# A change to a kernel

A Trainium2 kernel in raw Bass. Each change is traced through the code before it is run; then its result is given, and at the end why.

## The inputs

From the reference program:

~~~python
kernel_name = 'mk_cond_seq_d4_seqx_r4_11be6b'
~~~

The reference program's inputs, by name, type and shape:

~~~text
x: float32 [16, 256, 288]
cond_1152: float32 [16, 288]
L0_cond_P: float32 [288, 64]
L0_cond_W: float32 [2016, 288]
L0_cond_b: float32 [2016]
L1_cond_W_qkv: float32 [288, 864]
L1_cond_b_qkv: float32 [864]
L1_cond_W_proj: float32 [288, 288]
L1_cond_b_proj: float32 [288]
L1_cond_W_fc1: float32 [288, 1152]
L1_cond_b_fc1: float32 [1152]
L1_cond_W_fc2: float32 [1152, 288]
L1_cond_b_fc2: float32 [288]
L1_cond_W_ada: float32 [288, 1728]
L1_cond_b_ada: float32 [1728]
L2_cond_qkv_w: float32 [288, 864]
L2_cond_qkv_b: float32 [864]
L2_cond_out_w: float32 [288, 288]
L2_cond_out_b: float32 [288]
L2_cond_w1: float32 [288, 1152]
L2_cond_b1: float32 [1152]
L2_cond_w2: float32 [1152, 288]
L2_cond_b2: float32 [288]
L2_cond_ada_w: float32 [288, 1728]
L2_cond_ada_b: float32 [1728]
L3_cond_w_qkv: float32 [288, 864]
L3_cond_b_qkv: float32 [864]
L3_cond_w_proj: float32 [288, 288]
L3_cond_b_proj: float32 [288]
L3_cond_w_fc1: float32 [288, 1152]
L3_cond_b_fc1: float32 [1152]
L3_cond_w_fc2: float32 [1152, 288]
L3_cond_b_fc2: float32 [288]
L3_cond_w_ada: float32 [288, 1728]
L3_cond_b_ada: float32 [1728]
~~~

## The kernel

This version passes the check below. Parts that the changes do not touch are left out, as marked.

~~~python
from contextlib import ExitStack
import concourse.bass as bass
from concourse import mybir
F32 = mybir.dt.float32
F32R = mybir.dt.float32r
ALU = mybir.AluOpType
ACT = mybir.ActivationFunctionType
AX = mybir.AxisListType
P = 128
B, T, C = 16, 256, 288
R = 64
L = 3
H = 16
HD = C // H
KC, NCH = 96, 3
FF = 4 * C
# ... lines 17 to 21 left out
STACK_LOW = slice(R, KC + 1)
# ... lines 23 to 25 left out
NG = H // 4
NF = FF // P
# ... lines 28 to 30 left out
IN_COLS = V_START + C
# ... lines 32 to 34 left out
def rotation_setup(nc, dram, keep):
    mods, u_twice, g_rot = keep["mods"], keep["u_twice"], keep["g_rot"]
    ident = keep["ident"]
    with ExitStack() as ctx:
        def sb(name, shape, dt=F32):
            return ctx.enter_context(nc.sbuf_tensor(name, shape, dt))
        def sem(name):
            return ctx.enter_context(nc.semaphore(name))
        cond = sb("cond", [KC, NCH, B])
        silu_c = sb("silu_c", [KC + 1, NCH, B])
        w_ada = sb("w_ada", [KC + 1, L, NCH, ADA])
        gates = sb("gates", [B, L, 2 * C])
        w_rot = sb("w_rot", [KC + 1, NCH, R * R])
# ... lines 48 to 60 left out
        p_nat = sb("p_nat", [KC, NCH, R])
# ... lines 62 to 81 left out
        s_wada = [sem(f"s_wada{l}") for l in range(L)]
        s_bada = [sem(f"s_bada{l}") for l in range(L)]
# ... lines 84 to 137 left out
        def _(sp):
# ... lines 139 to 144 left out
            for n in range(4):
                part = slice(n * 1024, (n + 1) * 1024)
                sp.dma_start(w_rot[0:KC, :, part], dram["w_rot"][0:KC, :, part]).then_inc(s_wrot[n], 16)
            sp.dma_start(w_rot[KC:KC + 1, NCH - 1, :], dram["w_rot"][KC:KC + 1, NCH - 1, :]).then_inc(s_brot, 16)
            for l in range(L):
                sp.dma_start(w_ada[0:KC, l, :, :], dram["w_ada"][l, 0:KC]).then_inc(s_wada[l], 16)
                sp.dma_start(w_ada[KC:KC + 1, l, NCH - 1, :], dram["w_ada"][l, KC:KC + 1, NCH - 1, :])\
# ... lines 152 to 158 left out
            sp.wait_ge(s_gates, 2 * L)
# ... lines 160 to 162 left out
        def _(act):
# ... lines 164 to 189 left out
            for _ in elimination(act, step, skew=skew):
                pass
        @block.tensor
        def _(pe):
            mm = nc.tensor.matmul
            pe.wait_ge(s_p, 32)
            for c in range(NCH):
                last = mm(ps_a[0:R, 0, 0:R], p_nat[:, c, :], p_nat[:, c, :], start=c == 0, stop=c == NCH - 1)
# ... lines 198 to 216 left out
            def skew(n, parity):
                pe.wait_ge(s_rot_out, n + 1)
                for c in range(NCH):
                    k = KC + (c == NCH - 1)
                    last = mm(ps_b[0:B, parity, :], silu_c[0:k, c, :], w_rot[0:k, c, bass.ds(n * 512, 512)],
                              start=c == 0, stop=c == NCH - 1)
# ... lines 223 to 230 left out
            def modulation(l, outputs):
# ... lines 232 to 237 left out
                for n in outputs:
                    src, width = n // 3 * MOD_WIDTH + n % 3 * P, (P, P, KC)[n % 3]
                    for c in range(NCH):
                        k = KC + (c == NCH - 1)
                        mm(ada_ps[0:width, 0, n * B:(n + 1) * B], w_ada[0:k, l, c, src:src + width],
                           silu_c[0:k, c, :], start=c == 0, stop=c == NCH - 1)
            def gate_rows(l):
                for n in range(2):
                    src = GATE_START + n * C
                    for c in range(NCH):
                        k = KC + (c == NCH - 1)
                        last = mm(ada_ps[0:B, n, 192:192 + C], silu_c[0:k, c, :], w_ada[0:k, l, c, src:src + C],
                                  start=c == 0, stop=c == NCH - 1)
# ... lines 251 to 278 left out
            for c in range(NCH):
# ... lines 280 to 289 left out
        def _(dve):
# ... lines 291 to 318 left out
            def top_steps(j, parity):
# ... lines 320 to 328 left out
                V.tensor_scalar(c[5], c[3], norm, alpha, ALU.subtract, ALU.subtract).then_inc(s_top, 1)
                V.tensor_scalar(beta, c[3], norm, None, ALU.subtract).then_inc(s_top, 1)
# ... lines 331 to 350 left out
            for _ in gram_steps(0, 0):
                pass
            def square(r, n):
                dve.wait_ge(s_sq_ps, NPAIR * r + n + 1)
                for m, part in ((e_mat, slice(0, P)), (f_mat, slice(P, 2 * P))):
# ... lines 356 to 360 left out
            def modulation_out(l):
                dve.wait_ge(s_ada_ps, l + 1)
                out = ada_ps[:, 0, 0:12 * B].rearrange("p (k c b) -> p k c b", c=3, b=B)
                here = slice(l * B, (l + 1) * B)
                for rows, c in ((slice(0, P), slice(0, 2)), (slice(0, KC), slice(2, 3))):
                    for k in range(2):
                        V.tensor_copy(mods[rows, k, c, here], out[rows, k, c, :]).then_inc(s_ada_out, 1)
                    for k in range(2, 4):
                        V.tensor_scalar(mods[rows, k, c, here], out[rows, k, c, :], 1.0, None,
# ... lines 370 to 375 left out
            for half in range(2):
                h = slice(half * R, (half + 1) * R)
# ... lines 378 to 406 left out
            scaled_sum(f_mat, even[:, :, :], 0.5, blocks(ps_a), ALU.subtract).then_inc(s_sq, 2 * NPAIR)
# ... lines 408 to 424 left out
            u_ps = ps_a[0:KC, 0, 0:NCH * R].rearrange("p (c r) -> p c r", r=R)
# ... lines 426 to 431 left out
def apply_rotation(nc, dram, keep):
    ident, u_twice, g_rot = keep["ident"], keep["u_twice"], keep["g_rot"]
    with ExitStack() as ctx:
        def sb(name, shape, dt=F32):
            return ctx.enter_context(nc.sbuf_tensor(name, shape, dt))
        def sem(name):
            return ctx.enter_context(nc.semaphore(name))
        AHEAD = 4
        x_in = sb("r_x", [P, AHEAD, 2, C])
        x_t = sb("r_xt", [KC, 2, NCH, T])
# ... lines 442 to 465 left out
        def follows(m, k, n):
            return not isinstance(m, int) or AHEAD * m + k + n < B
        @block.sync
        def _(sp):
# ... lines 470 to 481 left out
        def _(act):
# ... lines 483 to 505 left out
        def _(pe):
            pe.sem_inc(s_d_ps, PRE_D)
            def transposes(m, k, ahead):
                slot, turn = (k + ahead) % AHEAD, (k + ahead) // AHEAD
                pe.wait_ge(s_x[slot], 16 * (m + turn) + 16)
                for c in range(NCH):
# ... lines 512 to 516 left out
            def into_subspace(i, k):
                pe.wait_ge(s_xt, 2 * i + 2)
                for c in range(NCH):
                    last = nc.tensor.matmul(z_ps[:, k % 2, 0:T], u_twice[:, c, :], x_t[:, k % 2, c, :],
                                            start=c == 0, stop=c == NCH - 1)
# ... lines 522 to 542 left out
        def _(dve):
# ... lines 544 to 559 left out
def layers(nc, dram, keep):
    dram["sum_scratch"] = nc.dram_tensor("sum_scratch", (4, 2 * 512), F32, kind="Internal").ap()
    ident, mods = keep["ident"], keep["mods"]
    with ExitStack() as ctx:
        def sb(name, shape, dt=F32):
            return ctx.enter_context(nc.sbuf_tensor(name, shape, dt))
        def sem(name):
            return ctx.enter_context(nc.semaphore(name))
        SLOTS = 3
        w_in = [sb(f"w_in{i}", [P, 3 - i, IN_COLS], F32R) for i in range(2)]
        w_out = [sb(f"w_out{i}", [P, NG, C], F32R) for i in range(2)]
        w_up = [sb(f"w_up{i}", [P, 3 - i, FF], F32R) for i in range(2)]
        w_down = [sb(f"w_down{i}", [P, NF, C], F32R) for i in range(2)]
        b_down = sb("b_down", [P, C], F32R)
        staging = sb("staging", [P, SLOTS, 3 * C])
# ... lines 575 to 593 left out
        k_stack = sb("k_stack", [P, H // 2, 2, T], F32R)
        v_sb = sb("v_sb", [P, 2, H, 32])
# ... lines 596 to 605 left out
        scores = [ctx.enter_context(nc.psum_tensor(f"scores{i}", [P, 2, 2, T], F32)) for i in range(2)]
        pv_ps = ctx.enter_context(nc.psum_tensor("pv_ps", [P, 512], F32))
        mlp2_ps = ctx.enter_context(nc.psum_tensor("mlp2_ps", [P, 512], F32))
        att_ps = ctx.enter_context(nc.psum_tensor("att_ps", [P, 512], F32))
        mlp_ps = ctx.enter_context(nc.psum_tensor("mlp_ps", [P, 512], F32))
        qk_bank = (att_ps, mlp_ps, att_ps)
        token_bank = (mlp_ps, mlp2_ps)
        up_bank = (mlp_ps, mlp2_ps)
        s_init = sem("s_init")
        s_kinit = sem("s_kinit")
        s_half = sem("s_half")
        s_stage = [sem(f"s_stage{n}") for n in range(SLOTS)]
        s_w_high = sem("s_w_high")
        s_w_low = sem("s_w_low")
        s_xin = sem("s_xin")
        s_xmid = sem("s_xmid")
        s_gate_a = sem("s_gate_a")
        s_gate_f = sem("s_gate_f")
        s_stats = [sem("s_stats_a"), sem("s_stats_m")]
        s_var = [sem("s_var_a"), sem("s_var_m")]
        s_rstd = [sem("s_rstd_a"), sem("s_rstd_m")]
        s_pow = [sem("s_pow_a"), sem("s_pow_m")]
        s_xhat_a = sem("s_xhat_a")
        s_xhat_m = sem("s_xhat_m")
        s_tr_a = sem("s_tr_a")
        s_tr_m = sem("s_tr_m")
        s_h_a = sem("s_h_a")
        s_h_m = sem("s_h_m")
# ... lines 634 to 642 left out
        s_v_ps = sem("s_v_ps")
# ... lines 644 to 667 left out
        s_down = sem("s_down")
# ... lines 669 to 674 left out
        PRE_EXP, PRE_PV, G_PRE, PRE2, PRE = 2, 2, 2, 2, 1
# ... lines 676 to 678 left out
        def piece(name, high, low, low_rows, view, rows, cols):
            return dict(name=name, high=high, low=low, low_rows=low_rows, view=view, rows=rows, cols=cols)
        def chunks(name, pair, c, cols):
            if c < 2:
                return piece(name, pair[0][:, c, cols], pair[1][:, c, cols], slice(0, P), (slice(0, P), c, cols), P,
                             cols.stop - cols.start)
            stack = pair[0][0:STACK, 2, cols]
            return piece(name, stack, stack, STACK_LOW, (slice(0, STACK), 2, cols), STACK, cols.stop - cols.start)
        def groups(name, pair, n, size):
            g = slice(size * n, size * n + size)
            return piece(name, pair[0][:, g, :], pair[1][:, g, :], slice(0, P), (slice(0, P), g, slice(0, C)), P, size * C)
        pieces = [chunks("w_in", w_in, c, slice(0, IN_COLS)) for c in range(NCH)]
# ... lines 691 to 697 stand in the diff
        NP = len(pieces)
        OF = {name: range(a, b) for name, a, b in (("w_in", 0, 3), ("w_out", 3, 5), ("w_up", 5, 11), ("w_down", 11, 15))}
        def staged(n):
            p = pieces[n]
            part = staging[0:p["rows"], n % SLOTS, 0:p["cols"]]
            return part.rearrange("p (a c) -> p a c", c=C) if p["name"] in ("w_out", "w_down") else part
        def qkv_order(tile, rows_as_given):
            qk_part = tile[:, 0:2 * C if rows_as_given else V_START]
            if rows_as_given:
                pairs = qk_part.rearrange("p (b c) -> p b c", c=PAIR)
                return [pairs[:, 0:5, :], pairs[:, 8:13, :], pairs[:, 5:7, :], pairs[:, 13:16, :],
                        pairs[:, 7, :].rearrange("p (a c) -> p a c", c=HD), tile[:, 2 * C:3 * C]]
            tiles = qk_part.rearrange("p (m c) -> p m c", c=QK_ROWS)
            return [tiles[:, 0:5, 0:PAIR], tiles[:, 0:5, PAIR:2 * PAIR], tiles[:, 0:2, 2 * PAIR:3 * PAIR],
                    tiles[:, 2:5, 2 * PAIR:3 * PAIR], tiles[:, 0:2, 3 * PAIR:QK_ROWS], tile[:, V_START:IN_COLS]]
        def conversion(n, rows):
            p = pieces[n]
            if p["name"] != "w_in":
                return [(p["high"][rows], p["low"][rows], staged(n)[rows])]
            return list(zip(qkv_order(p["high"][rows], False), qkv_order(p["low"][rows], False),
                            qkv_order(staged(n)[rows], True)))
        def whole_run(engine, prologue, half_step, epilogue):
            prologue()
            half_step(0, 0)
            with engine.Fori(0, L - 1) as l:
# ... lines 723 to 728 left out
            half_step(L - 1, 1)
            with engine.Fori(2, B - 2) as b:
                half_step(L - 1, b)
            half_step(L - 1, B - 2)
            half_step(L - 1, B - 1)
            epilogue()
        def neighbours(l, b):
            start = isinstance(l, int) and isinstance(b, int) and l == 0 and b == 0
            final = isinstance(l, int) and isinstance(b, int) and l == L - 1
            return not start, not (final and b >= B - 1), not (final and b >= B - 2)
        def at(b, n):
            return isinstance(b, int) and b == n
        @block.sync
        def _(sp):
# ... lines 743 to 754 left out
            def into_stack(j, part, src, rows, units, signal):
                sp.dma_start(q_stack[PAIR * j:PAIR * j + PAIR, units, :].bitcast(F32),
                             qk[part][rows, src, :].bitcast(F32)).then_inc(signal, 16)
            def head_into_stack(j, par, part, src, row, units, signal, key=True):
                dest = slice(PAIR * j + HD * par, PAIR * j + HD * par + HD)
                stack = k_stack[dest, units, par, :] if key else q_stack[dest, units, :]
                sp.dma_start(stack.bitcast(F32), qk[part][row:row + HD, src, :].bitcast(F32)).then_inc(signal, 16)
            Q_PARTS, K_PARTS = (0, 1, 0), (0, 0, 1)
            def stacks(it, first=False):
# ... lines 764 to 766 left out
                for j in range(3):
                    into_stack(j, Q_PARTS[j], slice(0, 5), slice(0, PAIR), slice(0, 5), s_stack_a)
                for j in range(3):
                    for par in range(2):
                        head_into_stack(j, par, K_PARTS[j], slice(0, 5), PAIR + HD * par, slice(0, 5), s_stack_a)
                hold(s_st, 8 * it + PRE)
                for j in range(3):
                    into_stack(j, Q_PARTS[j], slice(0, 2), slice(2 * PAIR, 3 * PAIR), slice(5, 7), s_stack_b)
                    for par in range(2):
                        head_into_stack(j, par, Q_PARTS[j], slice(par, par + 1), 3 * PAIR, slice(7, 8), s_stack_b, key=False)
                for j in range(3):
                    for par in range(2):
                        head_into_stack(j, par, K_PARTS[j], slice(2, 5), 2 * PAIR + HD * par, slice(5, 8), s_stack_b)
# ... lines 780 to 788 left out
            def gate(it, tile, which, signal, free, count):
                hold(free, count)
                row = gate_rows[bass.ds(it, 1), which * C:(which + 1) * C]
                sp.dma_start(tile[:, :], row.rearrange("a c -> (a c)").partition_broadcast(P)).then_inc(signal, 16)
            def prologue():
                load_x_in(1, 1)
                sp.wait_ge(s_kinit, 5)
                stacks(0, first=True)
                negated_maxima(0)
            def half_step(l, b):
                it = l * B + b
                before, after, after_next = neighbours(l, b)
# ... lines 801 to 803 left out
                if after_next:
                    load_x_in(it + 2, (b + 2) % B if isinstance(b, int) else b + 2)
# ... lines 806 to 810 left out
                if before:
                    store(it - 1, (b - 1) % B if isinstance(b, int) else b - 1)
            def epilogue():
                store(L * B - 1, B - 1)
            whole_run(sp, prologue, half_step, epilogue)
            sp.wait_ge(s_x_st, 16 * B * (L + 1))
        @block.gpsimd
        def _(pool):
            tt = nc.gpsimd.tensor_tensor
# ... lines 820 to 825 left out
            def inverse_deviation(order, it):
# ... lines 827 to 830 left out
                tt(rstd[:, 1, :], rstd[:, 0, :], minus_half[:, :], ALU.pow).then_inc(s_rstd[order], 1)
            def low(out, full, high, signal):
                tt(out, full, high.bitcast(F32), ALU.subtract).then_inc(signal, 1)
            def stage(l, n):
                src = dram[pieces[n]["name"]][bass.ds(l, 1)]
                if pieces[n]["name"] == "b_down":
                    src = src.rearrange("l p c -> (l p) c")
                else:
                    src = src.rearrange("l p a c -> (l p) a c")[pieces[n]["view"]]
                pool.dma_start(staged(n), src).then_inc(s_stage[n % SLOTS], 16)
            def low_weights(name, l, which=None, last_layer=False):
                for n in OF[name] if which is None else [OF[name][k] for k in which]:
                    p = pieces[n]
                    rows = p["low_rows"]
                    pool.wait_ge(s_w_high, NP * l + n + 1)
                    for high, low_part, full in conversion(n, rows):
                        last = tt(low_part, full, high.bitcast(F32), ALU.subtract)
                    last.then_inc(s_w_low, 1)
                    follower = (l, n + SLOTS) if n + SLOTS < NP else (l + 1, n % SLOTS)
# ... lines 850 to 855 stand in the diff
            def prologue():
# ... lines 857 to 863 stand in the diff
                attention_low(1)
            def half_step(l, b):
                it = l * B + b
                before, after, after_next = neighbours(l, b)
                if before:
                    add_attention(it - 1)
                    inverse_deviation(1, it - 1)
# ... lines 871 to 888 stand in the diff
                for half in range(2):
                    pool.wait_ge(s_o_norm, 2 * it + half + 1)
                    low(o_att[1][:, half, :], o_full[:, half, :], o_att[0][:, half, :], s_o_lo)
# ... lines 892 to 898 stand in the diff
                pool.wait_ge(s_xmid, 16 * it + 16)
                for t in range(2):
                    pool.wait_ge(s_proj_gated, 2 * it + t + 1 + PRE)
                    tt(x_one[:, t, :], x_mid[:, t, :], gated[:, t, :], ALU.add).then_inc(s_x_one, 1)
            def mlp_low(it):
                pool.wait_ge(s_hhi_m, 3 * it + 2)
                low(h_mlp[1][:, :, :], h_full[:, 0:2, :], h_mlp[0][:, 0:2, :], s_hlo_m)
            def hidden_low(it, n):
                tiles = slice(2 * n, min(2 * n + 2, NF))
                width = (tiles.stop - tiles.start) * T
                pool.wait_ge(s_gelu, 2 * (UP_USES * it + n + 1))
                low(hidden[1][:, tiles, :].rearrange("p a t -> p (a t)"), g_full[:, n % 2, 0:width],
                    hidden[0][:, tiles, :].rearrange("p a t -> p (a t)"), s_g_lo)
            def add_mlp(it):
                for t in range(2):
# ... lines 914 to 916 left out
                    tt(x_out[:, t, :], x_one[:, t, :], gated[:, t, :], ALU.add).then_inc(s_x_out, 1)
            def epilogue():
                it = L * B - 1
# ... lines 920 to 927 left out
        def _(act):
# ... lines 929 to 934 left out
            def high_weights(name, l, which=None):
                for n in OF[name] if which is None else [OF[name][k] for k in which]:
                    act.wait_ge(s_stage[n % SLOTS], 16 * (l * (NP // SLOTS) + n // SLOTS + 1))
                    for high, _, full in conversion(n, slice(0, pieces[n]["rows"])):
                        last = evict(high, full, ACT.Copy)
                    last.then_inc(s_w_high, 1)
            def attention_modulate(it, chunks, a_before, m_before):
                if 0 in chunks:
# ... lines 943 to 948 left out
                for c in chunks:
                    act.wait_ge(s_tr_a, TRS * it + c // 2 + 1)
                    rows = P if c < 2 else KC
                    bank = att_ps if c < 2 else pv_ps
                    evict(h_full[0:rows, c, :], bank[0:rows, (c % 2) * T:(c % 2 + 1) * T], ACT.Identity,
                          scale=mods[0:rows, 2, c, bass.ds(it, 1)], bias=mods[0:rows, 0, c, bass.ds(it, 1)])\
                        .then_inc(s_h_a, 1)
            def qk_high(it, n):
# ... lines 957 to 960 left out
                tiles = slice(2 * n, min(2 * n + 2, QK_TILES))
                rows = qk_rows_of(2 * n)
                width = (tiles.stop - tiles.start) * T
                evict(qk[0][0:rows, tiles, :].rearrange("p a t -> p (a t)"), qk_bank[n][0:rows, 0:width], ACT.Copy)\
                    .then_inc(s_qk_hi, 1)
            def v_evict(it, kt):
                act.wait_ge(s_v_ps, 2 * it + kt + 1 + PRE)
                if kt == 0:
                    act.wait_ge(s_pv, NG * it + PRE_PV)
                evict(v_sb[:, kt, :, 0:HD], att_ps[:, 0:C].rearrange("p (h d) -> p h d", d=HD), ACT.Copy)\
# ... lines 971 to 1001 left out
                    act.dma_start(inv_sum[32 * i:32 * i + 32, :, :].rearrange("d h t -> d (h t)"),
                                  dram["inv_scratch"][i].partition_broadcast(32)).then_inc(s_inv_ld, 16)
            def gelu(it, n):
                act.wait_ge(s_up, UP_USES * it + n + 1 + PRE)
                act.wait_ge(s_g_lo, UP_USES * it + max(n - 1, 0) + G_PRE)
                if n == 0:
                    act.wait_ge(s_down, 2 * it + PRE)
                tiles = slice(2 * n, min(2 * n + 2, NF))
                width = (tiles.stop - tiles.start) * T
                bank = up_bank[n % 2]
                evict(g_full[:, n % 2, 0:width], bank[:, 0:width], ACT.Gelu_apprx_tanh).then_inc(s_gelu, 1)
# ... lines 1013 to 1019 stand in the diff
                act.wait_ge(s_init, 5)
                act.wait_ge(s_kinit, 5)
                for kt in range(2):
                    v_evict(0, kt)
                attention_modulate(1, (0, 1, 2), 1, None)
                high_weights("w_out", 0)
            def half_step(l, b):
                it = l * B + b
                before, after, after_next = neighbours(l, b)
                negate_maxima(it)
                for n in range(3):
                    if after:
                        qk_high(it + 1, n)
                    if n < 2:
                        if at(b, 1):
                            high_weights("w_up", l, (n + 1,))
                        exponentials(it, n)
                for u in range(2, 5):
                    exponentials(it, u)
                    if at(b, 0) and before and u == 3:
                        act.wait_ge(s_proj, 2 * it + PRE)
                        high_weights("w_out", l)
                    if at(b, 1):
                        high_weights("w_up", l, (u + 1,))
# ... lines 1044 to 1052 stand in the diff
                if after:
                    v_evict(it + 1, 0)
                if before:
                    load_table(ACT.Gelu_apprx_tanh)
                    gelu(it - 1, 0)
                load_sums(it)
                if after:
# ... lines 1060 to 1067 stand in the diff
                        if n == 3:
                            spread_inverse(it, (0, 1))
                    spread_inverse(it, (2, 3))
                    load_table(ACT.Exp)
                else:
                    store_inverse(it)
# ... lines 1074 to 1081 stand in the diff
                it = L * B - 1
                for n in range(UP_USES):
                    gelu(it, n)
            whole_run(act, prologue, half_step, epilogue)
        @block.tensor
        def _(pe):
            mm = nc.tensor.matmul
            pe.sem_inc(s_st, PRE)
            pe.sem_inc(s_down, PRE)
            pe.sem_inc(s_pv, PRE_PV)
            for sm in (s_v_ps, s_up, s_max_ps, s_proj):
                pe.sem_inc(sm, PRE)
            pe.sem_inc(s_tr_m, PRE)
            pe.wait_ge(s_init, 4)
            def split(out, high, low_part, weights, steps, start=True, stop=True):
                n, total = 0, 3 * len(steps)
                for s in steps:
                    a, c = s
                    for left, w in ((high, 0), (high, 1), (low_part, 0)):
# ... lines 1101 to 1108 left out
            def transposes(it, bank, chunks, done):
                for c in chunks:
# ... lines 1111 to 1115 left out
            def attention_transposes(it, v_before=True):
                pe.wait_ge(s_xhat_a, 4 * it + 4)
                if v_before:
                    pe.wait_ge(s_v, 2 * it + PRE)
                    pe.wait_ge(s_o_full, 2 * it - 2 + PRE)
                transposes(it, att_ps, (0, 1), s_tr_a)
                transposes(it, pv_ps, (2,), s_tr_a)
# ... lines 1123 to 1130 left out
            def qk_tiles(it, n, m_between=True):
                if n == 0:
# ... lines 1133 to 1135 left out
                    pe.wait_ge(s_h_a, NCH * it + NCH)
                elif n == 1:
                    if m_between:
                        pe.wait_ge(s_proj_gated, 2 * it - 3 + PRE)
                    elif it > 0:
# ... lines 1141 to 1143 left out
                for m in range(2 * n, min(2 * n + 2, QK_TILES)):
                    cols = slice(m * QK_ROWS, m * QK_ROWS + qk_rows_of(m))
                    for count, (w, h) in enumerate(channel_steps(w_in, h_att)):
# ... lines 1147 to 1149 left out
            def values(it, kt):
# ... lines 1151 to 1154 left out
                for count, (w, h) in enumerate(channel_steps(w_in, h_att)):
                    last = mm(att_ps[:, 0:C], h[:, kt * P:(kt + 1) * P], w[:, V_START:IN_COLS],
                              start=count == 0, stop=count == 6)
                last.then_inc(s_v_ps, 1)
            def score_unit(it, u):
# ... lines 1160 to 1167 left out
                r = slice(0, PAIR_ROWS)
                for par in range(2):
                    for qt in range(2):
                        last = mm(scores[u % 2][:, par, qt, :], q_stack[r, u, qt * P:(qt + 1) * P],
                                  k_stack[r, u, par, :], start=True, stop=True)
                last.then_inc(s_score, 1)
            def maxima_transposes(it, after):
                pe.wait_ge(s_max, 8 * it + 8)
                pe.wait_ge(s_h_a, NCH * (it + 2 if after else it + 1))
# ... lines 1177 to 1181 left out
            def shifted_unit(it, u):
# ... lines 1183 to 1186 left out
                r = slice(0, SHIFTED_ROWS)
                for par in range(2):
                    for kt in range(2):
                        last = mm(scores[u % 2][:, par, kt, :], k_stack[r, u, par, kt * P:(kt + 1) * P],
                                  q_stack[r, u, :], start=True, stop=True)
                last.then_inc(s_st, 1)
            def weighted_values(it, g):
# ... lines 1194 to 1197 left out
                for kt in range(2):
                    for i in range(4):
                        u = 2 * g + i // 2
                        last = mm(pv_ps[32 * i:32 * i + 32, (g % 2) * T:(g % 2 + 1) * T], v_sb[:, kt, 4 * g + i, :],
                                  probs[:, u % 4, i % 2, kt, :], start=kt == 0, stop=kt == 1, tile_position=(0, 32 * i))
                last.then_inc(s_pv, 1)
            def projection(it, t):
# ... lines 1205 to 1207 left out
                split(token_bank[t][:, 0:C], o_att[0], o_att[1], w_out,
                      [(lambda o, g=g: o[:, g // 2, (g % 2) * T + t * P:(g % 2) * T + (t + 1) * P],
                        lambda w, g=g: w[:, g, :]) for g in range(NG)]).then_inc(s_proj, 1)
            def up(it, n):
                if n == 0:
                    pe.wait_ge(s_hlo_m, it + 1 + PRE)
                    pe.wait_ge(s_hhi_m, 3 * it + 3)
                    pe.wait_ge(s_h_m, NCH * it + NCH)
                elif n == 1:
# ... lines 1217 to 1219 left out
                for m in range(2 * n, min(2 * n + 2, NF)):
                    for count, (w, h) in enumerate(channel_steps(w_up, h_mlp)):
                        last = mm(up_bank[n % 2][:, (m % 2) * T:(m % 2 + 1) * T], w[:, m * P:(m + 1) * P], h,
                                  start=count == 0, stop=count == 6)
                last.then_inc(s_up, 1)
            def down(it, t, part):
                if part == 0:
                    if t == 0:
                        pe.wait_ge(s_gelu, 2 * (UP_USES * it + UP_USES))
                    mm(token_bank[t][:, 0:C], ones[:, :], b_down[:, :], start=True, stop=False)
                tiles = range(3 * part, 3 * part + 3)
                pe.wait_ge(s_g_lo, UP_USES * it + tiles[-1] // 2 + 1 + G_PRE)
                last = split(token_bank[t][:, 0:C], hidden[0], hidden[1], w_down,
                             [(lambda h, m=m: h[:, m, t * P:(t + 1) * P], lambda w, m=m: w[:, m, :]) for m in tiles],
                             start=False, stop=part == 2)
                if part == 2:
                    last.then_inc(s_down, 1)
# ... lines 1237 to 1244 stand in the diff
                values(0, 1)
                attention_transposes(1)
                for u in range(8):
                    score_unit(0, u)
            def half_step(l, b):
                it = l * B + b
                before, after, after_next = neighbours(l, b)
                if before:
                    if at(b, 1):
                        weights_ready("w_out", l)
                    projection(it - 1, 0)
                maxima_transposes(it, after)
                if before:
                    projection(it - 1, 1)
                if after and at(b, B - 1):
                    weights_ready("w_in", l + 1)
                for n in range(3):
                    if after:
                        qk_tiles(it + 1, n, m_between=before)
# ... lines 1264 to 1266 left out
                if before:
                    mlp_transposes(it - 1, after)
                shifted_unit(it, 4)
                shifted_unit(it, 5)
                weighted_values(it, 1)
                shifted_unit(it, 6)
                if after:
                    values(it + 1, 0)
                shifted_unit(it, 7)
                weighted_values(it, 2)
                weighted_values(it, 3)
# ... lines 1278 to 1302 stand in the diff
                projection(it, 1)
                mlp_transposes(it, False)
                for n in range(UP_USES):
                    up(it, n)
                for t in range(2):
                    for part in range(3):
                        down(it, t, part)
            whole_run(pe, prologue, half_step, epilogue)
        @block.vector
        def _(dve):
            tt = nc.vector.tensor_tensor
            nc.vector.memset(ones[:, :].bitcast(F32), 1.0).then_inc(s_init, 1)
            nc.vector.memset(h_att[0][:, 2, :].bitcast(F32), 1.0).then_inc(s_init, 1)
            nc.vector.memset(h_mlp[0][:, 2, :].bitcast(F32), 1.0).then_inc(s_init, 1)
            nc.vector.memset(b_down[:, :].bitcast(F32), 0.0).then_inc(s_init, 1)
# ... lines 1318 to 1328 left out
            def x_hats(order, it, x_tile, done):
                dve.wait_ge(s_var[order], 2 * it + 2)
                dve.wait_ge(s_rstd[order], it + 1)
                for t in range(2):
                    for out, part in ((x_hat[:, t, 0:C], x_tile[:, t, :]),
                                      (x_hat[:, t, C:MOD_WIDTH].rearrange("p (n c) -> p n c", n=2),
                                       x_tile[:, t, 2 * P:C].unsqueeze(1).to_broadcast([P, 2, C - 2 * P]))):
                        nc.vector.tensor_scalar(out, part, mean_var[:, t, 0:1], rstd[:, 1, t:t + 1],
                                                ALU.subtract, ALU.mult).then_inc(done, 1)
# ... lines 1338 to 1342 left out
            def high(h, it, done):
                low_rows = slice(C - 2 * P, 2 * (C - 2 * P))
# ... lines 1345 to 1347 left out
                tt(h[low_rows, 2, :], h_full[low_rows, 2, :], h[low_rows, 2, :].bitcast(F32), ALU.subtract)\
                    .then_inc(done, 1)
            def attention_high(it):
                dve.wait_ge(s_h_a, NCH * it + NCH)
                dve.wait_ge(s_v_ps, 2 * it + PRE)
                high(h_att[0], it, s_hhi_a)
            def qk_low(it, n):
                dve.wait_ge(s_qk_hi, QK_USES * it + n + 1)
                tiles = slice(2 * n, min(2 * n + 2, QK_TILES))
                rows = qk_rows_of(2 * n)
                width = (tiles.stop - tiles.start) * T
# ... lines 1359 to 1364 stand in the diff
                    dve.wait_ge(s_max_ps, it + PRE)
                nc.vector.tensor_reduce(out=maxima[:, :, :, u].rearrange("p q r -> p r q"), in_=scores[u % 2][:, :, :, :],
                                        axis=AX.X, op=ALU.max).then_inc(s_max, 1)
            def inverse(it):
                dve.wait_ge(s_sum, 16 * it + 16)
                nc.vector.reciprocal(inv_few[:, :], sums[:, :]).then_inc(s_inv, 1)
            def normalise(it):
                dve.wait_ge(s_inv_ld, 64 * it + 64)
                dve.wait_ge(s_proj, 2 * it + PRE)
                for half in range(2):
                    tt(o_att[0][:, half, :], o_full[:, half, :], inv_sum[:, half, :], ALU.mult).then_inc(s_o, 1)
            def gate_projection(it):
                dve.wait_ge(s_gate_a, 16 * it + 16)
                for t in range(2):
                    dve.wait_ge(s_proj, 2 * it + t + 1 + PRE)
                    dve.wait_ge(s_x_out, 2 * it - 1 + t + PRE2)
                    tt(gated[:, t, :], token_bank[t][:, 0:C], gate_a[:, :], ALU.mult).then_inc(s_proj_gated, 1)
            def mlp_norm(it):
                norm(1, it, x_one, lambda t: dve.wait_ge(s_x_one, 2 * it + t + 1 + PRE), s_xhat_m)
            def mlp_modulate(it, h_before):
                dve.wait_ge(s_hlo_a, h_before)
                for c in range(NCH):
                    dve.wait_ge(s_tr_m, TRS * it + c // 2 + 1 + PRE)
                    rows = P if c < 2 else KC
                    dve.sem_inc(s_tick[2], 1)
                    bank = mlp_ps if c < 2 else mlp2_ps
                    nc.vector.tensor_scalar(h_full[0:rows, c, :], bank[0:rows, (c % 2) * T:(c % 2 + 1) * T],
                                            mods[0:rows, 3, c, bass.ds(it, 1)], mods[0:rows, 1, c, bass.ds(it, 1)],
                                            ALU.mult, ALU.add).then_inc(s_h_m, 1)
            def mlp_high(it):
                dve.wait_ge(s_h_m, NCH * it + NCH)
                dve.wait_ge(s_up, UP_USES * it + PRE)
                high(h_mlp[0], it, s_hhi_m)
            def gate_down(it, t):
                if t == 0:
                    dve.wait_ge(s_gate_f, 16 * it + 16)
                dve.wait_ge(s_down, 2 * it + t + 1 + PRE)
                tt(gated[:, t, :], token_bank[t][:, 0:C], gate_f[:, :], ALU.mult).then_inc(s_down_gated, 1)
# ... lines 1403 to 1410 stand in the diff
                ones_rows = v_sb[last_rows].rearrange("p k h d -> p (k h d)").rearrange("p (u t) -> p u t", t=T)
                for par in range(2):
                    for u in (0, 4):
# ... lines 1414 to 1420 stand in the diff
                dve.wait_ge(s_tr_a, TRS)
                x_hats(0, 1, x_in, s_xhat_a)
                attention_high(1)
                for u in range(8):
                    unit_max(0, u)
            def half_step(l, b):
                it = l * B + b
                before, after, after_next = neighbours(l, b)
                if before:
                    gate_projection(it - 1)
                    mlp_norm(it - 1)
                if after:
                    qk_low(it + 1, 0)
                if before:
                    dve.wait_ge(s_tr_a, TRS * (it + 2 if after else it + 1))
                    x_hats(1, it - 1, x_one, s_xhat_m)
                if after:
                    qk_low(it + 1, 1)
                    qk_low(it + 1, 2)
                if before:
                    mlp_modulate(it - 1, it + 2 if after else it + 1)
                    mlp_high(it - 1)
                if after_next:
                    attention_norm(it + 2)
                if after_next:
# ... lines 1446 to 1452 stand in the diff
                    if u == 6 and after_next:
                        attention_high(it + 2)
                    if u == 6 and before:
                        gate_down(it - 1, 0)
                    if after:
                        unit_max(it + 1, u)
                if before:
                    gate_down(it - 1, 1)
            def epilogue():
                it = L * B - 1
                gate_projection(it)
# ... lines 1464 to 1471 left out
def _in_chunks(np, weight, bias):
    n = weight.shape[1]
    out = np.zeros((KC + 1, NCH, n), weight.dtype)
    out[0:KC] = weight.reshape(NCH, KC, n).transpose(1, 0, 2)
    out[KC, NCH - 1] = bias
# ... lines 1477 to 1496 left out
_LAYERS = [
    dict(qkv=("L1_cond_W_qkv", "L1_cond_b_qkv"), out=("L1_cond_W_proj", "L1_cond_b_proj"),
         up=("L1_cond_W_fc1", "L1_cond_b_fc1"), down=("L1_cond_W_fc2", "L1_cond_b_fc2"),
         ada=("L1_cond_W_ada", "L1_cond_b_ada")),
    dict(qkv=("L2_cond_qkv_w", "L2_cond_qkv_b"), out=("L2_cond_out_w", "L2_cond_out_b"),
         up=("L2_cond_w1", "L2_cond_b1"), down=("L2_cond_w2", "L2_cond_b2"),
         ada=("L2_cond_ada_w", "L2_cond_ada_b")),
    dict(qkv=("L3_cond_w_qkv", "L3_cond_b_qkv"), out=("L3_cond_w_proj", "L3_cond_b_proj"),
         up=("L3_cond_w_fc1", "L3_cond_b_fc1"), down=("L3_cond_w_fc2", "L3_cond_b_fc2"),
         ada=("L3_cond_w_ada", "L3_cond_b_ada")),
]
def _layout(np, inputs):
# ... lines 1509 to 1511 left out
    index = np.zeros((R, R), np.int64)
    index[upper] = np.arange(len(upper[0]))
    index = index + index.T
    signs = (np.triu(np.ones((R, R)), 1) - np.tril(np.ones((R, R)), -1)) * 2.0 ** -SQUARINGS
    b_down = np.zeros((L, R // 2 + 1, C), f)
    for n, w in enumerate(_LAYERS):
        b_down[n, [0, R // 2]] = a[w["down"][1]]
    pick = lambda key, lay: np.stack([lay(np, a[w[key][0]], a[w[key][1]]) for w in _LAYERS])
    return {
        "x": a["x"].reshape(B, 2, P, C).transpose(0, 2, 1, 3),
        "cond_t": a["cond_1152"].T.reshape(NCH, KC, B).transpose(1, 0, 2),
        "p_t": a["L0_cond_P"].T,
        "p_nat": a["L0_cond_P"].reshape(NCH, KC, R).transpose(1, 0, 2),
        "w_rot": _in_chunks(np, a["L0_cond_W"].T[:, index.reshape(-1)], a["L0_cond_b"][index.reshape(-1)]),
        "w_ada": pick("ada", _modulation),
        "w_in": pick("qkv", _stacked),
        "w_out": pick("out", _by_head),
        "w_up": pick("up", _stacked),
        "w_down": np.stack([a[w["down"][0]].reshape(NF, P, C).transpose(1, 0, 2) for w in _LAYERS]),
# ... lines 1531 to 1535 left out
def build(nc, dram):
    dram["v_scratch"] = nc.dram_tensor("v_scratch", (B, R * R), F32, kind="Internal").ap()
    dram["gate_scratch"] = nc.dram_tensor("gate_scratch", (L, B, 2 * C), F32, kind="Internal").ap()
    dram["qk_scratch"] = nc.dram_tensor("qk_scratch", (2, 2, H // 2, 2, HD, T), F32, kind="Internal").ap()
    dram["inv_scratch"] = nc.dram_tensor("inv_scratch", (4, 2 * 512), F32, kind="Internal").ap()
    with ExitStack() as ctx:
        def sb(name, shape):
            return ctx.enter_context(nc.sbuf_tensor(name, shape, F32))
        keep = {"ident": sb("ident", [P, P]), "mods": sb("mods", [P, 4, 3, L * B])}
        with ExitStack() as inner:
            for name, shape in (("u_twice", [KC, NCH, P]), ("g_rot", [P, NPAIR, C])):
# ... lines 1547 to 1565 left out
~~~

## The check

Each version is built for the chip and then run in the instruction-level simulator with its race detector on. The run must end, and the outputs must be finite and agree with the reference within bounds. A version can fail by a data race, a semaphore race, a deadlock, NaN or inf, wrong values, a read of memory that it has not written, or a refusal by the build. The simulator fills memory that was never written with NaN and refuses most reads of bytes that still belong to an earlier tile.

## Change 1, to the kernel above

~~~diff
--- before.py
+++ after.py
@@ -691,7 +691,7 @@
         for p in pieces:
             p["cols"], p["view"] = 3 * C, (p["view"][0], p["view"][1], slice(0, 3 * C))
         pieces += [groups("w_out", w_out, n, 2) for n in range(2)]
-        pieces += [chunks("w_up", w_up, c, slice(n * 576, n * 576 + 576)) for c in range(NCH) for n in range(2)]
+        pieces += [chunks("w_up", w_up, c, slice(n * 576, n * 576 + 576)) for n in range(2) for c in range(NCH)]
         pieces += [groups("w_down", w_down, n, 3) for n in range(3)]
         bias_rows = b_down[0:R // 2 + 1, :]
         pieces += [piece("b_down", bias_rows, bias_rows, slice(R // 2, R // 2 + 1), None, R // 2 + 1, C)]
@@ -850,6 +850,13 @@
                     pool.wait_ge(s_w_low, NP * l + n + 1)
                     if n + SLOTS < NP or not last_layer:
                         stage(*follower)
+            def stage_behind(name, l, last_layer=False):
+                for n in OF[name]:
+                    pool.wait_ge(s_w_low, NP * l + n + 1)
+                    if n + SLOTS < NP:
+                        stage(l, n + SLOTS)
+                    elif not last_layer:
+                        stage(l + 1, n % SLOTS)
             def attention_low(it):
                 pool.wait_ge(s_hhi_a, 3 * it + 2)
                 low(h_att[1][:, :, :], h_full[:, 0:2, :], h_att[0][:, 0:2, :], s_hlo_a)
@@ -857,7 +864,9 @@
                 for n in range(SLOTS):
                     stage(0, n)
                 inverse_deviation(0, 0)
-                low_weights("w_in", 0)
+                nc.gpsimd.memset(v_sb[:, :, :, :], 1.0).then_inc(s_init, 1)
+                nc.gpsimd.memset(k_stack[:, :, :, :].bitcast(F32), 0.0).then_inc(s_kinit, 1)
+                stage_behind("w_in", 0)
                 attention_low(0)
                 inverse_deviation(0, 1)
                 low_weights("w_out", 0)
@@ -871,18 +880,18 @@
                 if at(b, 0) and before:
                     low_weights("w_out", l)
                 if at(b, 1):
-                    low_weights("w_up", l)
+                    low_weights("w_up", l, (0, 1, 2))
                 if before:
                     mlp_low(it - 1)
                 if after_next:
                     inverse_deviation(0, it + 2)
                 if at(b, 1):
-                    low_weights("w_down", l, (0,))
+                    low_weights("w_up", l, (3, 4, 5))
                 if before:
                     for n in range(UP_USES):
-                        if at(b, 1) and n in (1, 2):
-                            low_weights("w_down", l, (1,) if n == 1 else (2, 3), last_layer=isinstance(l, int) and l == L - 1)
                         hidden_low(it - 1, n)
+                if at(b, 1):
+                    stage_behind("w_down", l, last_layer=isinstance(l, int) and l == L - 1)
                 for half in range(2):
                     pool.wait_ge(s_o, 2 * it + half + 1)
                     tt(o_full[:, half, :], o_full[:, half, :], inv_sum[:, half, :], ALU.mult).then_inc(s_o_norm, 1)
@@ -892,7 +901,7 @@
                 if after_next:
                     attention_low(it + 2)
                 if at(b, B - 2) and after_next:
-                    low_weights("w_in", l + 1)
+                    stage_behind("w_in", l + 1)
                 if before:
                     add_mlp(it - 1)
             def add_attention(it):
@@ -1013,7 +1022,6 @@
                 evict(hidden[0][:, tiles, :].rearrange("p a t -> p (a t)"), bank[:, 0:width], ACT.Gelu_apprx_tanh)\
                     .then_inc(s_gelu, 1)
             def prologue():
-                high_weights("w_in", 0)
                 attention_modulate(0, (0, 1, 2), None, None)
                 for n in range(QK_USES):
                     qk_high(0, n)
@@ -1044,9 +1052,6 @@
                 exponentials(it, 5)
                 copy_o(it, 0)
                 exponentials(it, 6)
-                if at(b, 1):
-                    act.wait_ge(s_down, 2 * it - 2 + PRE)
-                    high_weights("w_down", l, (0,))
                 exponentials(it, 7)
                 copy_o(it, 1)
                 gather_sums(it)
@@ -1060,8 +1065,6 @@
                     v_evict(it + 1, 1)
                 if before:
                     for n in range(1, UP_USES):
-                        if at(b, 1) and n in (1, 2):
-                            high_weights("w_down", l, (1,) if n == 1 else (2, 3))
                         gelu(it - 1, n)
                         if n == 2:
                             store_inverse(it)
@@ -1074,8 +1077,6 @@
                     spread_inverse(it, range(4))
                 if after_next:
                     attention_modulate(it + 2, (0, 1, 2), None if before else it + 2, it if before else None)
-                if at(b, B - 2) and after_next:
-                    high_weights("w_in", l + 1)
                 if at(b, 0):
                     high_weights("w_up", l, (0,))
             def epilogue():
@@ -1237,8 +1238,8 @@
             def weights_ready(name, l):
                 pe.wait_ge(s_w_low, NP * l + OF[name].stop)
             def prologue():
+                attention_transposes(0, v_before=False)
                 weights_ready("w_in", 0)
-                attention_transposes(0, v_before=False)
                 for n in range(QK_USES):
                     qk_tiles(0, n, m_between=False)
                 values(0, 0)
@@ -1278,25 +1279,27 @@
                 m = it - 1
                 if before:
                     if at(b, 1):
-                        weights_ready("w_up", l)
+                        pe.wait_ge(s_w_low, NP * l + OF["w_up"].start + 3)
                     up(m, 0)
                 if after:
                     values(it + 1, 1)
                 if before:
                     for n in range(1, UP_USES):
+                        if at(b, 1) and n == 2:
+                            weights_ready("w_up", l)
                         up(m, n)
-                    if at(b, 1):
-                        weights_ready("w_down", l)
                 if after:
                     score_unit(it + 1, 0)
                     score_unit(it + 1, 1)
                 if after_next:
                     attention_transposes(it + 2)
+                if at(b, 1):
+                    weights_ready("w_down", l)
                 for n in range(6):
+                    if before:
+                        down(m, n // 3, n % 3)
                     if after:
                         score_unit(it + 1, n + 2)
-                    if before:
-                        down(m, n // 3, n % 3)
             def epilogue():
                 it = L * B - 1
                 projection(it, 0)
@@ -1359,6 +1362,17 @@
                 tt(qk[1][0:rows, tiles, :].rearrange("p a t -> p (a t)"), qk_bank[n][0:rows, 0:width],
                    qk[0][0:rows, tiles, :].rearrange("p a t -> p (a t)").bitcast(F32), ALU.subtract)\
                     .then_inc(s_qk_lo, 1)
+            def convert_weights(name, l):
+                for n in OF[name]:
+                    dve.wait_ge(s_stage[n % SLOTS], 16 * (l * (NP // SLOTS) + n // SLOTS + 1))
+                    for high, _, full in conversion(n, slice(0, pieces[n]["rows"])):
+                        last = nc.vector.tensor_copy(high, full)
+                    last.then_inc(s_w_high, 1)
+                for n in OF[name]:
+                    dve.wait_ge(s_w_high, NP * l + n + 1)
+                    for high, low_part, full in conversion(n, pieces[n]["low_rows"]):
+                        last = tt(low_part, full, high.bitcast(F32), ALU.subtract)
+                    last.then_inc(s_w_low, 1)
             def unit_max(it, u):
                 dve.wait_ge(s_score, 8 * it + u + 1)
                 if u == 0:
@@ -1403,8 +1417,8 @@
             def prologue():
                 attention_norm(0)
                 x_hats(0, 0, x_in, s_xhat_a)
-                nc.vector.memset(v_sb[:, :, :, :], 1.0).then_inc(s_init, 1)
-                nc.vector.memset(k_stack[:, :, :, :].bitcast(F32), 0.0).then_inc(s_kinit, 1)
+                convert_weights("w_in", 0)
+                attention_high(0)
                 dve.wait_ge(s_init, 5)
                 dve.wait_ge(s_kinit, 1)
                 last_rows = slice(P - 32, P)
@@ -1414,7 +1428,6 @@
                         nc.vector.tensor_scalar(k_stack[last_rows, u:u + 4, par, :], ones_rows,
                                                 ident[last_rows, PAIR_ROWS + par:PAIR_ROWS + par + 1], None,
                                                 ALU.mult).then_inc(s_kinit, 1)
-                attention_high(0)
                 for n in range(QK_USES):
                     qk_low(0, n)
                 attention_norm(1)
@@ -1446,7 +1459,12 @@
                     dve.wait_ge(s_tr_a, TRS * (it + 2))
                     dve.wait_ge(s_tr_m, TRS * it + PRE)
                     x_hats(0, it + 2, x_in, s_xhat_a)
+                if at(b, 1):
+                    convert_weights("w_down", l)
                 inverse(it)
+                if at(b, B - 2) and after_next:
+                    dve.wait_ge(s_v_ps, 2 * it + 4 + PRE)
+                    convert_weights("w_in", l + 1)
                 for u in range(8):
                     if u == 3:
                         normalise(it)
~~~

### Trace

1. The hunks in order.
   - `pieces` lists `w_up` half-major (indices 5..10).
   - Pool gains `stage_behind`, which waits on `s_w_low` and then issues the next `staging` DMA.
   - Pool's prologue takes over the memsets of `v_sb` and `k_stack` (`s_init`, `s_kinit`), and `stage_behind("w_in", 0)` replaces the lows.
   - Pool's half step splits the `w_up` lows in two and calls `stage_behind` for `w_down` and for the next `w_in`.
   - ACT loses `high_weights` for `w_in` and `w_down`, together with its wait on `s_down`.
   - PE moves `attention_transposes(0)` ahead of `weights_ready("w_in", 0)`, waits for `w_up` in two parts, waits for `w_down` later, and issues `down` before `score_unit`.
   - DVE gains `convert_weights`, used for `w_in` and `w_down`, moves `attention_high(0)`, drops two memsets, and waits on `s_v_ps` before the next layer's `w_in`.

2. Piece numbering. `w_in` is 0..2, `w_out` 3..4, `w_up` 5..10, the three `w_down` groups 11..13 and `b_down` 14. So `NP` = 15 and `SLOTS` = 3. `OF["w_down"]` is `range(11, 15)`, four pieces that include `b_down`. The slots n % 3 are 2, 0, 1, 2, so pieces 11 and 14 share slot 2.

3. Does the `w_up` reorder match the readers? Pieces 5, 6, 7 now hold columns 0..575 for c = 0, 1, 2, and 8, 9, 10 hold 576..1151. `up(m, 0)` uses columns 0..255 and `up(m, 1)` uses 256..511, both behind `OF["w_up"].start + 3` = 8. `up(m, 2)` uses 512..767 and comes after `weights_ready("w_up", l)`, value 11. The reads are covered.

4. Prologue, layer 0. Pool stages 0, 1, 2. `convert_weights("w_in", 0)` waits for `s_stage[0]`, `[1]`, `[2]` >= 16 and makes three highs, taking `s_w_high` to 3. It then makes three lows, taking `s_w_low` to 3. Pool's `stage_behind` waits for 1, 2, 3 and stages 3, 4, 5. All three `w_in` pieces occupy different slots, so the two-pass order completes. ACT's `w_out` highs need piece 3, staged after `s_w_low` = 1, hence after `s_w_high` = 3. Those increments are ordered.

5. Can Pool's `s_init` increment stand in for one of DVE's first four at `pe.wait_ge(s_init, 4)`? Pool's memset follows `inverse_deviation(0, 0)`, whose input is the variance DVE computes after its four memsets. The wait inside that function is left out, but its `rstd` result depends on that variance. On the printed lines there is no failure here. The `k_stack` memset comes before `dve.wait_ge(s_kinit, 1)`, and the `v_sb` one before `dve.wait_ge(s_init, 5)`, so DVE's reads and writes come later. Both operands are in SBUF, which Pool can write.

6. In-place low of the stacked chunk: `high` and `low` are the same tile, with lows on `STACK_LOW`. DVE waits for `s_w_high` >= n + 1 between its passes, and `full` is still in its slot for `w_in` because followers are staged only after `s_w_low`. This use closes.

7. `w_down` at l = 0, b = 1. Pool runs the lows of 5, 6, 7 and later of 8, 9, 10. The `follower` is n + 3, so these stage 8, 9, 10 and then 11, 12, 13. Piece 14 is not among them. Its only stager is `stage_behind("w_down", l, ...)` at n = 11: `pool.wait_ge(s_w_low, NP * l + n + 1)`, that is `s_w_low` >= 12, followed by `stage(0, 14)`.

8. DVE's first loop in `convert_weights("w_down", 0)`:
   - n = 11: `s_stage[2]` >= 16·(3 + 1) = 64.
   - n = 12: `s_stage[0]` >= 16·5 = 80.
   - n = 13: `s_stage[1]` >= 80.
   - n = 14: `s_stage[2]` >= 80.

   Slot 2 has received pieces 2, 5, 8 and 11, so it stands at 64. Reaching 80 needs piece 14.

9. Who raises `s_w_low` from 11 to 12? The low of piece 11 sits in DVE's second loop, `for n in OF[name]` with `last.then_inc(s_w_low, 1)`. That loop starts only after the first one has converted piece 14. Pool no longer makes this low, since `stage_behind` only waits. So DVE waits for the DMA of 14, Pool waits for DVE's low of 11, and neither can move. The cycle does not depend on timing.

10. Could another increment meet Pool's 12? Apart from DVE's, the `s_w_low` increments are Pool's own, and it is blocked after piece 10, the eleventh. ACT increments only `s_w_high`. The follower rule `n + SLOTS < NP` gives 14 to n = 11 alone. PE stops at `weights_ready("w_down", l)`, value 15. Nothing breaks the cycle.

11. Remaining places. `s_w_high` now has two writers. Piece 11 is staged after the low of 8, while ACT may still owe highs 9 and 10. DVE's increment for 11 is not visibly ordered after them, so Pool's waits for 10 and 11 could be met by the wrong increment. This is a possible semaphore race in the same half step. DVE's position also follows `attention_norm(it + 2)` and `x_hats`, which do not wait on those highs.

12. DVE's `w_in` conversion for l + 1 waits for `s_v_ps` >= 2·it + 4 + `PRE`, so all values of it + 1 have read the old `w_in`. PE's `down` before `score_unit` changes only queue order between different banks. The removed `s_down` wait guarded the old `w_down` contents. DVE's `gate_down(it - 2, 1)` of the previous half step waits for those matmuls where that step has one.

13. Weighing. The cycle of steps 7 to 10 closes on any schedule, in the first layer at b = 1. The shared count of step 11 is only possible, in the same half step, and ranks second. The forecast is that the run stops with DVE waiting for `s_stage[2]` at 80 and Pool for `s_w_low` at 12.

Verdict before the run: it deadlocks (chance of passing: 3 in 100).

### Result

The version failed with a semaphore race.

~~~text
SemaphoreRace: DVE (I-10691) increments semaphore 163:s_w_high from 11 to 12 and is not ordered after Pool (I-3389)'s wait for it >= 10, which can be met by Activation (I-4437) (incremented it to 10) and also by this update: on hardware the wait may pass after either.
~~~

## Trying a fix

Step 11 found this: DVE's high of piece 11 takes `s_w_high` from 11 to 12 without ordering after Pool's wait for 10, piece 9's, which Activation meets. DVE must first wait for `s_w_low` at 11. Steps 7 to 10's cycle is mended too.

~~~diff
--- before.py
+++ after.py
@@ -888,9 +888,8 @@
                 if at(b, 1):
                     low_weights("w_up", l, (3, 4, 5))
+                    stage_behind("w_down", l, last_layer=isinstance(l, int) and l == L - 1)
                 if before:
                     for n in range(UP_USES):
                         hidden_low(it - 1, n)
-                if at(b, 1):
-                    stage_behind("w_down", l, last_layer=isinstance(l, int) and l == L - 1)
                 for half in range(2):
                     pool.wait_ge(s_o, 2 * it + half + 1)
@@ -1364,4 +1363,5 @@
                     .then_inc(s_qk_lo, 1)
             def convert_weights(name, l):
+                dve.wait_ge(s_w_low, NP * l + OF[name].start)
                 for n in OF[name]:
                     dve.wait_ge(s_stage[n % SLOTS], 16 * (l * (NP // SLOTS) + n // SLOTS + 1))
@@ -1369,5 +1369,4 @@
                         last = nc.vector.tensor_copy(high, full)
                     last.then_inc(s_w_high, 1)
-                for n in OF[name]:
                     dve.wait_ge(s_w_high, NP * l + n + 1)
                     for high, low_part, full in conversion(n, pieces[n]["low_rows"]):
~~~

Waiting for 11 lows orders DVE after Pool's `s_w_high` waits. Converting high then low per piece lets piece 14 be staged after piece 11. Staging before `hidden_low` avoids a likely cycle through `gelu`, `store_inverse` and `inverse`. ACT's `w_out` highs still follow all `w_in` highs through PE's `weights_ready` and `qk_high`. The main risk is a left-out wait, such as the one in `inverse_deviation` that orders the `s_init` increment; a pass is likelier than not. Chance of passing: 80 in 100.

The patched version passed the check.

The pass confirms the three hunks together; none was run alone, and the patched version was not run on a chip. The patch cures the fault: DVE's highs of `w_down` now follow all eleven lows. The word "must" before the patch is too strict: a wait for `s_w_high` at 11 would also order DVE's increments, after the ACT increments that Pool's waits count. It gives up their overlap with ACT's highs of pieces 9 and 10, and `hidden_low` now waits behind `stage_behind`. The `gelu`, `store_inverse` and `inverse` cycle rests on a left-out wait. No further place to mend shows.

## Why change 1 failed

The rule behind the message: an increment that a wait did not count, but that could also meet it, must be ordered after that wait, or after the increments that it counted. Before the change only ACT's in-order stream raised `s_w_high`, which protected Pool's waits.

The second rule is for a slot used twice in one group: where the second is staged only after the first is finished, the engine that finishes the first must do so before it waits for the second.

A chip could be harmed (not run): with an early DVE increment, Pool subtracts a high part of piece 9 that ACT has not written, so its low is wrong.

The trace in hindsight. Step 13 went wrong: it ranked the cycle first as closing "on any schedule", and called the shared count of step 11 "only possible". It did not check which event comes first. In DVE's first loop, piece 11's `last.then_inc(s_w_high, 1)` comes before the wait for piece 14, where the cycle closes, so the increment at fault is issued before the hang. The missing order is also a property of the code: ACT had already brought the count to 11, so no unlucky timing was needed.

Step 11 had the right semaphore, piece and wait, but called them "not visibly ordered" and stopped there.

The count in steps 7 and 8 holds. The deadlock was never reported by a run, because the race stopped the failing version first. The patched version does not have this cycle: DVE makes piece 11's low before it waits for piece 14.

Steps 9 and 13 probably name the wrong place for Pool to stop. Pool reaches `stage_behind("w_down", ...)` only after every `hidden_low(it - 1, n)`, and the one for n = 3 needs `gelu(it - 1, 3)`, which ACT issues after `store_inverse(it)`. The body of `store_inverse` is left out, but it presumably waits for `inverse(it)`, which DVE issues after `convert_weights("w_down", l)`. Pool would then stop in `hidden_low`, before its wait for `s_w_low` at 12. The patched version moves the staging ahead of that loop.

To carry over. When a second engine starts to increment a counting semaphore, check each wait on it for an increment by the new engine that is ordered neither after that wait nor after the increments that it counted. When a deadlock is also found, place the unordered increment before or after the point where the queues stop before ranking the two.
